# A change to a kernel

A Trainium2 kernel in raw Bass. Each change is traced through the code before it is run; then its result is given, and at the end why.

## The inputs

From the reference program:

~~~python
kernel_name = 'mk_gps_d1_gnn_r8_c30f04'
~~~

The reference program's inputs, by name, type and shape:

~~~text
x: float32 [1250, 512]
src: int32 [20000]
dst: int32 [20000]
L0_gnn_eps: float32 []
L0_gnn_W1: float32 [512, 1024]
L0_gnn_b1: float32 [1024]
L0_gnn_g1: float32 [1024]
L0_gnn_be1: float32 [1024]
L0_gnn_W2: float32 [1024, 512]
L0_gnn_b2: float32 [512]
L0_gnn_g2: float32 [512]
L0_gnn_be2: float32 [512]
L0_mix_Wq: float32 [512, 512]
L0_mix_bq: float32 [512]
L0_mix_Wk: float32 [512, 512]
L0_mix_bk: float32 [512]
L0_mix_Wv: float32 [512, 512]
L0_mix_bv: float32 [512]
L0_mix_Wp: float32 [512, 512]
L0_mix_bp: float32 [512]
L0_ffn_hash_proj: float32 [4, 512, 64]
L0_ffn_W1: float32 [64, 512, 256]
L0_ffn_W2: float32 [64, 256, 512]
~~~

## The kernel

This version passes the check below. Parts that the changes do not touch are left out, as marked.

~~~python
import concourse.bass as bass
from concourse import mybir
from contextlib import ExitStack
F32 = mybir.dt.float32
I32 = mybir.dt.int32
U32 = mybir.dt.uint32
BF16 = mybir.dt.bfloat16
F16 = mybir.dt.float16
F32R = mybir.dt.float32r
ALU = mybir.AluOpType
ACT = mybir.ActivationFunctionType
AX = mybir.AxisListType
N = 1250
NT = 10
D = 512
# ... lines 16 to 24 left out
NX, NY = 9, 6
# ... lines 26 to 28 left out
def rows(i):
    return min(128, N - 128 * i)
# ... lines 31 to 44 left out
def front_schedule():
# ... lines 46 to 63 left out
    for i in range(NT):
        k = begin + pair * i
        xt = k - (3.0 if i else 1.5)
# ... lines 67 to 121 left out
    for t in range(8):
        at(last + 4.4 + 2.6 * t, "w1h", t)
        at(last + 5.4 + 2.6 * t, "w1l", t)
# ... lines 125 to 146 stand in the diff
        for b in banks:
            filled[b] += 1
        plan[key] = [(b, filled[b]) for b in banks]
    mix, nb = 0, 0
    for step in order:
        kind = step[0]
        if kind == "xt":
# ... lines 154 to 172 left out
        elif kind in ("flag", "z"):
# ... lines 174 to 176 left out
        elif kind in ("m", "p"):
# ... lines 178 to 196 left out
    for step in expert_order():
# ... lines 198 to 200 left out
def expert_order():
    order = [("tr", 0)]
    for r in range(32):
        order += [("tr", r + 1)] if r + 1 < 32 else []
        order.append(("up", r))
        order += [("down", r - 1)] if r >= 2 else []
        order.append(("hid", r))
        order += [("down", 0)] if r == 0 else []
    return order + [("down", 31)]
def gnn_mix_moe(nc, x_in, edg_in, chk_in, low_in, w1g, w2g, wqkvp, hp_in, vec_in, brow_in, cst_in, we_in, out):
# ... lines 211 to 217 stand in the diff
        def sem(name):
            return ctx.enter_context(nc.semaphore("s_" + name))
        mm, transpose = nc.tensor.matmul, nc.tensor.transpose
        V, A, G = nc.vector, nc.scalar, nc.gpsimd
# ... lines 222 to 228 left out
        def big(first, size):
            return BIG1[:, first:first + size] if first < SPLIT else BIG2[:, first - SPLIT:first - SPLIT + size]
# ... lines 231 to 233 left out
        def by(ap, k):
            return ap.rearrange("p (k n) -> p k n", k=k)
        XA = sb("XA", [128, NT, D])
        CST = sb("CST", [128, 743])
        VEC = sb("VEC", [128, 45])
        XG4 = sb("XG4", [128, D])
        KSUM = sb("KSUM", [128, D])
        KVB = sb("KVB", [128, 4, 128])
        KSB = sb("KSB", [128, 4, 128])
# ... lines 243 to 250 left out
        ST = sb("ST", [128, NT, 6])
        MV = sb("MV", [128, NT, 2])
        RR = sb("RR", [128, NT])
        NM = sb("NM", [128, NT])
# ... lines 255 to 265 left out
        PS = ctx.enter_context(nc.psum_tensor("PS", [128, 8, 512], F32))
# ... lines 267 to 276 left out
        XT0, XN0, AT0, QT0, KK0, TM0, RW0, BR0, OH0 = 0, 10000, 20240, 27896, 32896, 34944, 36992, 41088, 42112
# ... lines 278 to 302 left out
        ZR = [XG4[:, 0:418], KVB[:, :, :].rearrange("p r e -> p (r e)")[:, 0:418], XG4[:, 0:418]]
        ML, MH = by(rounded(AT0, 2048), 4), by(rounded(AT0 + 2048, 2048), 4)
        MHf = MH.bitcast(F32)
        W1, W1L, W1H = by(big(XN0, 4096), 8), by(rounded(XN0, 4096), 8), by(rounded(XN0 + 4096, 4096), 8)
        W1Hf = W1H.bitcast(F32)
        W2, W2L, W2H = by(big(KK0, 4096), 8), by(rounded(KK0, 4096), 8), by(rounded(RW0, 4096), 8)
        W2Hf = W2H.bitcast(F32)
        H1AT = [QT0 + N * t for t in range(4)] + [AT0 + N * t for t in range(4)]
        H1, H1L = [big(a, N) for a in H1AT], [rounded(a, N) for a in H1AT]
        H1HAT = [AT0 + 4 * N, AT0 + 5 * N, BR0, BR0 + N, SPLIT - N, XN0, XN0 + 4096, XN0 + N]
# ... lines 313 to 319 stand in the diff
        OHW = big(TM0 + 512, 256)
# ... lines 321 to 334 stand in the diff
            return S1[:, off[0] - n:off[0]]
        IOTAQ = scr(64).bitcast(F16)
        BEFORE = scr(16).rearrange("p (a b) -> p a b", a=4)
        SAME = scr(20)
        MX, IR, RANK = scr(40), scr(40), scr(40)
        PICK = scr(80).rearrange("p (i k h) -> p i k h", i=NT, k=2)
        REST = scr(20)
        SEL = scr(10).bitcast(BF16)
# ... lines 343 to 348 stand in the diff
        OHE = RT[:, 0:640].bitcast(BF16).rearrange("p (i k e) -> p i k e", i=NT, k=2)
        PRD = RT[:, 640:1920].rearrange("p (i k e) -> p i k e", i=NT, k=2)
# ... lines 351 to 354 left out
        RT5 = [RT[:, q:q + D] for q in range(0, 4608, D)]
        XG = [TM2[:, 0, :], TM2[:, 1, :], TM2[:, 2, :], XG4[:, :], *RT5[0:NX - 4]]
        HG = S1[:, 900:1412].rearrange("p (s d) -> p s d", s=2)
# ... lines 358 to 366 stand in the diff
        HALVED = [NPR, 31]
        def slot(e):
            return e if e < NR else slot(2 * ((e - NR) // 2) + (e - NR) % 2)
        order = front_schedule()
        plan = bank_plan(order)
        ro = expert_order()
        def at_of(key):
            return plan[key][0]
        full = [sem(f"full{b}") for b in range(8)]
        moved = [sem(f"moved{b}") for b in range(8)]
        sd_row = [sem(f"d_row{i}") for i in range(NT)]
# ... lines 378 to 386 stand in the diff
         s_phi, s_ksum, s_g, s_ope, s_qr, s_qe, s_q, s_atr, s_agg, s_hth, s_htl, s_qz, s_qzl,
         s_kvt, s_mh) = (
# ... lines 389 to 400 stand in the diff
        EX = big(20240, 2048)
        L2 = big(22288, 20 * M2).rearrange("p (a q) -> p a q", a=20)
        R2F = big(24336, 20 * NEXP).rearrange("p (a e) -> p a e", a=20)
        V2 = big(26384, NEXP)[0:M2, :]
        V3 = big(26448, NEXP)[0:M2, :]
        T2 = big(26512, NEXP)[0:M2, :].bitcast(I32)
        S2 = big(26576, NEXP)[0:M2, :].bitcast(I32)
        IT, IS = big(26640, 1)[0:M2, :].bitcast(I32), big(26641, 1)[0:M2, :].bitcast(I32)
# ... lines 409 to 412 left out
        def stored(sems, last, n):
            return [(sems[q % n], 16 * (q // n + 1)) for q in range(max(0, last - n + 1), last + 1)]
# ... lines 415 to 419 left out
        def end_of_experts(eng):
# ... lines 421 to 423 left out
            for sm, value in stored(sd_ys, 31, NY):
                eng.wait_ge(sm, value)
        def tensor(pe):
# ... lines 427 to 435 left out
            for step in order:
# ... lines 437 to 470 left out
                elif kind == "ks":
                    b, use = bank(step)
                    pe.wait_ge(s_ksum, NT)
                    mm(PS[:, b, :], KVB[:, 0, :], KSUM[:, :], start=True, stop=True).then_inc(full[b], 1)
# ... lines 475 to 535 left out
                elif kind == "zb":
# ... lines 537 to 543 left out
                    for r in range(4):
                        b, use = plan[step][r]
                        g = slice(32 * r, 32 * r + 32)
                        mm(PS[:, b, 0:w], SELB[g, :], ZR[c][g, 0:w], start=True, stop=True).then_inc(full[b], 1)
# ... lines 548 to 563 left out
                elif kind == "m":
# ... lines 565 to 568 left out
                    mm(PS[:, b, :], KVB[:, r, :], WP[:, r, :], start=True, stop=True).then_inc(full[b], 1)
# ... lines 570 to 580 left out
            for t in range(8):
                for c, (o, w) in enumerate(CH):
                    b, use = bank(("h1", t, c))
                    if c == 0:
                        pe.wait_ge(s_w1s, t + 1)
# ... lines 586 to 600 left out
            for t in range(4):
                f = slice(128 * t, 128 * t + 128)
                for ks in (range(4), range(4, 8)):
                    for c, (o, w) in enumerate(CH):
# ... lines 605 to 607 left out
                        for k in ks:
                            if t == 0 and c == 0:
                                pe.wait_ge(s_w2s, k + 1)
                                pe.wait_ge(s_h1s, k + 1)
                            ins = products(PS[:, b, 0:w], W2H[:, k, f], W2L[:, k, f], H1H[k][:, o:o + w], H1L[k][:, o:o + w],
                                           k == 0, k == 7)
                        if ks[0] == 4:
                            ins.then_inc(full[b], 1)
                if t:
# ... lines 617 to 623 stand in the diff
                    ins.then_inc(full[b], 1)
            rows_of_x(3)
            for step in route_order():
                kind = step[0]
                if kind in ("lgp", "lgt"):
                    i, n, g = step[1], rows(step[1]), step[1] // 4
                    if kind == "lgp":
                        b, use = bank(("lg", i))
                        bh, uh = at_of("hpm")
                        pe.wait_ge(moved[bh], uh)
                    b, use = at_of(("lg", i))
# ... lines 635 to 641 stand in the diff
                    i, n, (b, use) = step[1], rows(step[1]), bank(step)
                    bx, ux = at_of(("xat", 3, i // 4))
                    pe.wait_ge(moved[bx], ux)
                    for k in range(4):
                        ins = transpose(PS[0:n, b, 128 * k:128 * k + 128], H2[:, k, 128 * i:128 * i + n], IDN)
                    ins.then_inc(full[b], 1)
            pe.wait_ge(s_pool, 3)
            pe.wait_ge(s_ohs, 2)
            b, use = bank("below0")
            mm(PS[:, b, 0:512], TRIB[:, :], OHS[:, 0:8, :], start=True, stop=False)
# ... lines 652 to 658 left out
            mm(PS[:, b, 64:128], ONEB[:, :], OHS[:, 0, :], start=False, stop=True).then_inc(full[b], 1)
            b, use = bank("slots")
            pe.wait_ge(s_par, 6)
            for j in range(20):
                if j % 10 == 0:
                    pe.wait_ge(s_lq, j // 10 + 1)
# ... lines 665 to 671 left out
            for step in ro:
# ... lines 673 to 675 left out
                if kind == "tr":
                    pe.wait_ge(sd_xg[r % NX], 16 * (r // NX + 1))
                    for k in range(4):
                        ins = transpose(PS[:, b, 128 * k:128 * k + 128], XG[r % NX][:, 128 * k:128 * k + 128], IDN)
                elif kind == "up":
                    bt, ut = at_of(("tr", r))
                    pe.wait_ge(moved[bt], ut)
                    if r in HALVED:
                        pe.wait_ge(sd_half, 32 * (HALVED.index(r) + 1))
# ... lines 685 to 711 left out
        def vector(dve):
            done = [0]
            def link(ins):
                done[0] += 1
                ins.then_inc(s_link, 1)
                dve.wait_ge(s_link, done[0])
# ... lines 718 to 720 left out
            dve.wait_ge(s_pool, 1)
            for step in order:
                kind = step[0]
                if kind == "prep" and step[1] == 0:
# ... lines 725 to 731 left out
                    V.scalar_tensor_tensor(KEYF, KBI, float(WIN), REL, ALU.mult, ALU.add).then_inc(s_key, 1)
# ... lines 733 to 797 left out
                elif kind == "ata":
# ... lines 799 to 802 left out
                    if g:
                        bp, up = at_of(("at", g - 1))
# ... lines 805 to 902 left out
            def norm(t, s, m, key, buf, gam, bet):
# ... lines 904 to 915 left out
                V.tensor_tensor(m[:, 7:8], bet, m[:, 6:7], ALU.subtract).then_inc(s_nb, 1)
            for t in range(8):
                if t >= 2:
                    dve.wait_ge(s_relu, t - 1)
# ... lines 920 to 925 left out
                V.tensor_tensor(W2L[:, t, :], W2[:, t, :], W2Hf[:, t, :], ALU.subtract).then_inc(s_w2s, 1)
                for q in ([t - 1] if t else []) + ([7] if t == 7 else []):
                    for c, (o, w) in enumerate(CH):
                        dve.wait_ge(s_h1h, 3 * q + c + 1)
                        ins = V.tensor_tensor(H1L[q][:, o:o + w], H1[q][:, o:o + w], H1Hf[q][:, o:o + w], ALU.subtract)
                    ins.then_inc(s_h1s, 1)
            def add_x(f):
                for g, (a, e) in enumerate(GROUPS):
# ... lines 934 to 936 left out
                    dve.wait_ge(s_relu, 9 + f if f < 3 else 12 + g)
                    V.tensor_tensor(H2[:, f, o:o + w], H2[:, f, o:o + w], PS[:, b, 0:w], ALU.add).then_inc(moved[b], 1)
            V.tensor_copy(TRIB[:, :], TRI).then_inc(s_ohs, 1)
# ... lines 940 to 947 left out
            for t in range(4):
                if t >= 2:
                    dve.wait_ge(s_relu, 8 + t - 1)
# ... lines 951 to 953 left out
                if t == 1:
                    b, use = at_of("hpm")
                    dve.wait_ge(full[b], use)
                    V.tensor_tensor(HP, HP, PS[:, b, 0:256].unsqueeze(1).broadcast_to([128, 4, 256]),
                                    ALU.subtract).then_inc(moved[b], 1)
            V.memset(LG[96:128, 36:40, :], 0.0).then_inc(s_lgz, 1)
            add_x(3)
            def pick():
# ... lines 962 to 974 left out
                V.scalar_tensor_tensor(SEL.rearrange("p (i k) -> p i k", i=NT), REST.rearrange("p (i k) -> p i k", i=NT), -1.0,
                                       VAL.unsqueeze(2).broadcast_to([128, NT, 2]), ALU.mult, ALU.add).then_inc(s_sel, 1)
                dve.wait_ge(s_sel, 1)
# ... lines 978 to 982 left out
                V.tensor_tensor(OHS, OHE[:, :, 0, :], OHE[:, :, 1, :], ALU.add).then_inc(s_ohs, 1)
                link(V.tensor_copy(SELI, SEL))
                V.tensor_scalar(ODDI, SELI, 1, None, ALU.bitwise_and).then_inc(s_sel, 1)
                dve.wait_ge(s_sel, 2)
                V.tensor_scalar(SELI, SELI, 1, None, ALU.arith_shift_right).then_inc(s_sel, 1)
                pairs = SEL.rearrange("p (i k) -> p i k", i=NT)
                V.tensor_tensor(SAME.rearrange("p (i k) -> p i k", i=NT)[:, :, 1:2], pairs[:, :, 0:1], pairs[:, :, 1:2],
                                ALU.is_equal).then_inc(s_sel, 1)
                dve.wait_ge(s_sel, 3)
                link(V.tensor_copy(PAIR, SELI))
                V.tensor_tensor(RP, IOTA[:, 0:32].unsqueeze(1).broadcast_to([128, 20, 32]),
                                PAIR.unsqueeze(2).broadcast_to([128, 20, 32]), ALU.is_equal).then_inc(s_sel, 1)
            for step in route_order():
                kind = step[0]
                if kind == "am":
# ... lines 998 to 1002 left out
                    link(V.tensor_reduce(MX[:, m].unsqueeze(2), LG[:, m, :], AX.X, ALU.max))
                    eq = EQB[:, 0:4 * (e - a), :]
# ... lines 1005 to 1024 stand in the diff
                b, use = at_of(f"below{q}")
                before = PS[:, b, 0:64 * (e - i)].rearrange("p (i e) -> p i e", e=NEXP).unsqueeze(2).broadcast_to(
                    [128, e - i, 2, NEXP])
                dve.wait_ge(full[b], use)
                V.tensor_tensor(PRD[:, i:e, :, :], OHE[:, i:e, :, :], before, ALU.mult).then_inc(moved[b], 1)
                dve.wait_ge(moved[b], use)
            link(V.tensor_reduce(RAW.unsqueeze(2), PRD.rearrange("p i k e -> p (i k) e"), AX.X, ALU.add))
            dve.wait_ge(s_par, 4)
            link(V.tensor_tensor(QS, RAW, SIGN, ALU.mult))
            link(V.tensor_tensor(QP, QS, BASE, ALU.add))
            for h in range(2):
                hs = slice(10 * h, 10 * h + 10)
                V.tensor_tensor(LQ[:, hs, :], IOTAQ.unsqueeze(1).broadcast_to([128, 10, 128]),
                                QP[:, hs].unsqueeze(2).broadcast_to([128, 10, 128]), ALU.is_equal).then_inc(s_lq, 1)
# ... lines 1039 to 1042 left out
            link(V.tensor_scalar(VIDX[:, 1, :], PS[:, b, 0:32], 0.5, 8192.0, ALU.is_lt, ALU.mult))
            V.scalar_tensor_tensor(SCIDX[:, :], PS[:, b, 0:32], -1.0, VIDX[:, 1, :], ALU.add, ALU.add).then_inc(moved[b], 1)
            dve.wait_ge(moved[b], use)
            V.tensor_scalar(TIDX[:, :], SCIDX[:, :], 1, None, ALU.arith_shift_right).then_inc(s_tidx, 1)
            b, use = at_of("most")
            dve.wait_ge(full[b], use)
# ... lines 1049 to 1054 stand in the diff
                    dve.wait_ge(full[b], use)
                    if r >= 2:
# ... lines 1057 to 1062 stand in the diff
                        dve.wait_ge(sd_ys[r % NY], 16 * (r // NY))
                    V.tensor_copy(YS[r % NY], PS[:, b, :]).then_inc(moved[b], 1)
            end_of_experts(dve)
# ... lines 1066 to 1076 stand in the diff
            act.dma_start(CST[:, :], cst_in[:, 0:743]).then_inc(sd_cst, 16)
            act.dma_start(WK, wqkvp[0].rearrange("(k p) n -> p k n", p=128)).then_inc(sd_w["k"], 16)
            act.dma_start(VEC[:, :], vec_in[:, :]).then_inc(sd_vec, 16)
# ... lines 1080 to 1084 left out
            for step in order:
                kind = step[0]
                if kind == "sq":
                    q = slice(*BATCH[step[1]])
                    act.wait_ge(s_st, BATCH[step[1]][1])
                    if step[1] == 0:
                        act.wait_ge(s_pool, 2)
                    A.activation(RR[:, q], MV[:, q, 1], ACT.Sqrt, bias=EPS[:, 0:1]).then_inc(s_sq, 1)
                elif kind == "xn":
                    i, n = step[1], rows(step[1])
                    act.wait_ge(s_rr, 1 + sum(i >= b for _, b in BATCH[:-1]))
                    A.activation(XN[0:n, i, :], XA[0:n, i, :], ACT.Identity, bias=NM[0:n, i:i + 1],
                                 scale=RR[0:n, i:i + 1]).then_inc(s_xn, 1)
                elif kind == "xtc":
# ... lines 1099 to 1101 left out
                    A.copy(XT[:, :, 128 * i:128 * i + n], pv).then_inc(moved[b], 1)
                elif kind == "xh":
                    i, n = step[1], rows(step[1])
                    act.wait_ge(s_xn, i + 1)
                    A.copy(XNH[0:n, i, :], XN[0:n, i, :]).then_inc(s_xh, 1)
                elif kind == "oh" and SRC_ON_ACT[step[1]]:
# ... lines 1108 to 1122 left out
                    A.activation(SRCOH[:, g % OHG, 0:m, :], DIF[:, d0:d0 + m, :], ACT.Relu, bias=ONE,
                                 scale=-1.0).then_inc(s_soa, 1)
                elif kind == "kexp":
# ... lines 1126 to 1130 left out
                    A.activation(w, u, ACT.Relu, bias=ONE[0:n, :], scale=-1.0).then_inc(s_kr, 1)
                    act.wait_ge(s_kr, i + 1)
                    A.activation(w, w, ACT.Exp, scale=-1.0).then_inc(s_ke, 1)
                elif kind == "gts":
                    for k in range(4):
# ... lines 1136 to 1139 left out
                        A.copy(GTS[:, k, :], PS[:, b, :]).then_inc(moved[b], 1)
                elif kind == "qact":
# ... lines 1142 to 1151 left out
                    A.activation(e1, PS[:, b, 0:w], ACT.Relu, bias=NBQ[:, r:r + 1], scale=-1.0).then_inc(s_qr, 1)
                    A.activation(QT[:, r, o:o + w], PS[:, b, 0:w], ACT.Identity, bias=BQ1[:, r:r + 1]).then_inc(moved[b], 1)
                    act.wait_ge(s_qr, m + 1)
                    A.activation(e1, e1, ACT.Exp, scale=-1.0).then_inc(s_qe, 1)
                elif kind == "conv":
# ... lines 1157 to 1163 left out
                    A.copy(ATR[j % 3][:, 0:w], AT16[:, i, o:o + w]).then_inc(s_atr, 1)
                elif kind == "qzh":
# ... lines 1166 to 1168 left out
                    A.copy(QZH[:, r, o:o + w], QT[:, r, o:o + w]).then_inc(s_qz, 1)
                elif kind == "hth":
# ... lines 1171 to 1173 left out
                    A.copy(HTH[:, f, o:o + w], XT[:, f, o:o + w]).then_inc(s_hth, 1)
                elif kind == "mh":
                    r, (b, use) = step[1], at_of(("m", step[1]))
                    act.wait_ge(full[b], use)
                    A.copy(MH[:, r, :], PS[:, b, :]).then_inc(s_mh, 1)
                elif kind == "w1h":
# ... lines 1180 to 1182 left out
                    A.copy(W1H[:, t, :], W1[:, t, :]).then_inc(s_w1h, 1)
            def norm(t, m, buf):
                act.wait_ge(s_nv, t + 1)
                A.activation(m[:, 3:4], m[:, 2:3], ACT.Sqrt).then_inc(s_ns, 1)
                act.wait_ge(s_nb, t + 1)
                for a, e in GROUPS if t == 11 else [(0, NT)]:
                    part = buf[:, 128 * a:min(128 * e, N)]
                    A.activation(part, part, ACT.Relu, bias=m[:, 7:8], scale=m[:, 5:6]).then_inc(s_relu, 1)
            for t in range(8):
                for c, (o, w) in enumerate(CH):
                    b, use = at_of(("h1", t, c))
                    act.wait_ge(full[b], use)
                    A.activation(H1[t][:, o:o + w], PS[:, b, 0:w], ACT.Identity, bias=b1[:, t:t + 1]).then_inc(moved[b], 1)
                norm(t, BMV[:, t % 2, :], H1[t])
                for q in ([t - 1] if t else []) + ([7] if t == 7 else []):
                    act.wait_ge(s_relu, q + 1)
# ... lines 1199 to 1201 left out
                    for c, (o, w) in enumerate(CH):
                        A.copy(H1H[q][:, o:o + w], H1[q][:, o:o + w]).then_inc(s_h1h, 1)
            for t in range(4):
                for c, (o, w) in enumerate(CH):
                    b, use = at_of(("h2", t, c))
                    act.wait_ge(full[b], use)
                    A.activation(H2[:, t, o:o + w], PS[:, b, 0:w], ACT.Identity, bias=b2[:, t:t + 1]).then_inc(moved[b], 1)
                norm(8 + t, BMV[:, t % 2, :], H2[:, t, :])
            for step in route_order():
                kind = step[0]
                if kind == "lgc":
                    i, n, (b, use) = step[1], rows(step[1]), at_of(("lg", step[1]))
# ... lines 1214 to 1239 stand in the diff
                if kind == "tr":
                    act.wait_ge(full[b], use)
                    if r >= 2:
                        bu, uu = at_of(("up", r - 2))
                        act.wait_ge(full[bu], uu)
                    A.copy(XTT[s][:, :], PS[:, b, :]).then_inc(moved[b], 1)
                elif kind == "up":
                    act.wait_ge(full[b], use)
# ... lines 1248 to 1254 stand in the diff
                full_act(act)
            for i in range(NT):
# ... lines 1257 to 1264 stand in the diff
            G.memset(MV[:, :, :], 1.0).then_inc(s_pool, 1)
            G.memset(big(AT0, 6390), 0.0)
            G.memset(EPS[:, :], 1e-5).then_inc(s_pool, 1)
            G.memset(ONEB[:, :], 1.0).then_inc(s_pool, 1)
            G.memset(KVB[:, 0, :], 1.0).then_inc(s_pool, 1)
            for step in order:
                kind = step[0]
                if kind == "phi":
                    i, n = step[1], rows(step[1])
                    u = PHI[i % 4][0:n, :]
                    pool.wait_ge(s_phi, i + 1)
                    if i == 0:
                        G.tensor_copy(KSUM[:, :], u).then_inc(s_ksum, 1)
                    else:
                        pool.wait_ge(s_ksum, i)
                        G.tensor_tensor(KSUM[0:n, :], KSUM[0:n, :], u, ALU.add).then_inc(s_ksum, 1)
                elif kind == "wide":
                    pool.wait_ge(s_key, NKEY["flag"])
                    far = pool.value_load(FLAGI[0:1, 0:1], min_val=0, max_val=2000)
                    with pool.If(far >= WIN):
                        wide_pool(pool)
            b, use = at_of(("m", 3))
# ... lines 1287 to 1292 stand in the diff
                                     bounds_check=N - 1, oob_is_err=False).then_inc(sd_xg[r % NX], 16)
            def scatter_pair(r):
                b, use = at_of(("down", r))
                pool.wait_ge(moved[b], use)
                G.indirect_dma_start(out=y_d[:, :], out_offset=bass.IndirectOffsetOnAxis(ap=SCIDX[:, r:r + 1], axis=0),
# ... lines 1298 to 1300 left out
            def chain(ins):
                step[0] += 1
                ins.then_inc(s_par, 1)
                pool.wait_ge(s_par, step[0])
            pool.wait_ge(s_sel, 4)
            chain(G.tensor_copy(ODD, ODDI))
            chain(G.tensor_scalar(SIGN, ODD, -2.0, 1.0, ALU.mult, ALU.add))
            chain(G.tensor_tensor(BASE, SAME, SIGN, ALU.mult))
            chain(G.tensor_tensor(BASE, BASE, ODD, ALU.subtract))
            pool.wait_ge(s_sel, 5)
# ... lines 1311 to 1318 stand in the diff
                gather_pair(r)
            b, use = at_of("slots")
            pool.wait_ge(moved[b], use)
            pool.wait_ge(sd_yz, 16 * 20)
            for r in range(32):
# ... lines 1324 to 1329 stand in the diff
            scatter_pair(31)
            end_of_experts(pool)
            most = pool.value_load(FLAGI[0:1, 1:2], min_val=0, max_val=2 * N)
            with pool.If(most >= 64):
                full_pool(pool)
        def sync(sp):
            def load_expert(e):
                sp.dma_start(ring[slot(e)], we_in[e]).then_inc(sd_we[e // 2 % NPR], 16)
            def load_half(e, h):
                sp.dma_start(ring[slot(e)][:, 1024 * h:1024 * h + 1024],
                             we_in[e][:, 1024 * h:1024 * h + 1024]).then_inc(sd_we[e // 2 % NPR] if h else sd_half, 16)
            sp.dma_start(EDG[:, :, :], edg_in.rearrange("p (a t) -> p a t", a=2)).then_inc(sd_edg, 16)
            sp.dma_start(CHK[:, 0:2, :], chk_in.rearrange("p (a t) -> p a t", a=2)).then_inc(sd_edg, 16)
            for i in range(NT):
                n = rows(i)
                sp.dma_start(XA[0:n, i, :], x_in[128 * i:128 * i + n, :]).then_inc(sd_row[i], 16)
                if i == 2:
                    sp.dma_start(LOROW[:, :], low_in[:, 0:NG]).then_inc(sd_edg, 16)
                    sp.dma_start(FRWi, low_in[:, NG:NG + ET]).then_inc(sd_edg, 16)
            sp.wait_ge(s_q, 12)
            sp.dma_start(WV, wqkvp[1].rearrange("(k p) n -> p k n", p=128)).then_inc(sd_w["v"], 16)
            sp.wait_ge(s_key, NKEY["flag"])
            for b, use in plan["agg", 2]:
                sp.wait_ge(full[b], use)
# ... lines 1354 to 1356 left out
            sp.dma_start(big(XN0, 4096), w1g[:, :]).then_inc(sd_w1, 16)
            b, use = at_of(("kvt",))
            sp.wait_ge(full[b], use)
            sp.dma_start(W2, w2g.rearrange("(k p) n -> p k n", p=128)).then_inc(sd_w2, 16)
            sp.wait_ge(s_pool, 5)
            for i in range(20):
                n = min(128, 2 * N - 128 * i)
                sp.dma_start(y_d[128 * i:128 * i + n, :], ZERO[0:n, :]).then_inc(sd_yz, 16)
            b, use = at_of(("h1", 7, 2))
            sp.wait_ge(full[b], use)
            sp.dma_start(HP, hp_in.rearrange("(k p) n -> p k n", p=128)).then_inc(sd_hp, 16)
            load_expert(0)
            load_expert(1)
            b, use = at_of(("h2", 3, 2))
# ... lines 1371 to 1382 stand in the diff
                if r == NPR:
                    b, use = at_of(("up", 0))
                    sp.wait_ge(full[b], use)
                    load_half(2 * r, 0)
                    load_half(2 * r + 1, 0)
                b, use = at_of(("down", r - NPR))
                sp.wait_ge(full[b], use)
# ... lines 1390 to 1395 left out
                    load_expert(2 * r + 1)
            b, use = at_of(("down", 26))
# ... lines 1398 to 1404 stand in the diff
                full_sp(sp)
            for i in range(NT):
                n = rows(i)
                sp.dma_start(YL[0:n, i, :, :], yv[128 * i:128 * i + n, :, :]).then_inc(sd_row[i], 16)
        def wide_dve(eng):
            n = [0]
            def link(ins):
                n[0] += 1
                ins.then_inc(ra["dve"], 1)
                eng.wait_ge(ra["dve"], n[0])
            for i in range(NT):
                m = rows(i)
                V.tensor_tensor(XNF[0:m, i, :], XNLf[0:m, i, :], XNHf[0:m, i, :], ALU.add).then_inc(ra["x"], 1)
            for i in range(NT):
# ... lines 1419 to 1421 left out
                V.tensor_scalar(XT[:, :, 128 * i:128 * i + m], pv, OPE[:, 0:1], None, ALU.mult).then_inc(ra["u"], 1)
            eng.wait_ge(ra["u"], NT)
            with eng.Fori(0, ET) as i:
                n[0] = 0
                link(V.tensor_copy(DC[:, 0:1], DSTC[:, bass.ds(i, 1)]))
                V.tensor_copy(IC[:, 0:1], SRCC[:, bass.ds(i, 1)]).then_inc(ra["idx"], 1)
                for q in range(5):
# ... lines 1429 to 1431 left out
                    if q == 4:
                        eng.sem_clear(ra["sum"])
                    win = XT[:, :, 250 * q:250 * q + 250].rearrange("p (b f) w -> p b f w", b=2)
                    add = PS[:, 4:6, 0:500].rearrange("p b (f w) -> p b f w", f=2)
                    link(V.tensor_tensor(win, add, win, ALU.add))
                eng.sem_clear(ra["dve"])
            n[0] = 0
            link(V.tensor_copy(HTH, XT))
            V.tensor_tensor(HTL, XT, HTHf, ALU.subtract).then_inc(ra["end"], 1)
            eng.sem_clear(ra["dve"])
        def wide_sp(eng):
# ... lines 1443 to 1447 left out
            eng.wait_ge(ra["end"], 1)
        def wide_pool(eng):
            eng.wait_ge(ra["s"], 16 * NT)
            with eng.Fori(0, ET):
                eng.wait_ge(ra["idx"], 1)
                eng.sem_clear(ra["idx"])
                G.indirect_dma_start(out=GXW, out_offset=None, in_=xn_d[:, :],
                                     in_offset=bass.IndirectOffsetOnAxis(ap=IC[:, 0:1], axis=0)).then_inc(fu["xg"], 16)
                eng.drain().then_inc(ra["row"], 1)
        def wide_pe(eng):
# ... lines 1458 to 1466 left out
            with eng.Fori(0, ET):
                eng.wait_ge(ra["row"], 1)
                eng.sem_clear(ra["row"])
                for q in range(5):
                    eng.wait_ge(ra["one"], q + 1)
                    if q == 4:
                        eng.sem_clear(ra["one"])
# ... lines 1474 to 1477 left out
            eng.wait_ge(ra["end"], 1)
        def take(eng, name, value):
            eng.wait_ge(fu[name], value)
            eng.sem_clear(fu[name])
        def full_dve(eng):
            n = [0]
            def link(ins):
                n[0] += 1
                ins.then_inc(fu["dve"], 1)
                eng.wait_ge(fu["dve"], n[0])
# ... lines 1488 to 1493 left out
            V.memset(DC[:, 0:1], 0.0).then_inc(fu["tab"], 1)
# ... lines 1495 to 1498 left out
            link(V.tensor_scalar(T2, T2, 1, None, ALU.arith_shift_right))
            link(V.tensor_scalar(V3, V2, 0.5, 8192.0, ALU.is_lt, ALU.mult))
            link(V.scalar_tensor_tensor(V3, V2, -1.0, V3, ALU.add, ALU.add))
            link(V.tensor_copy(S2, V3))
            eng.sem_clear(fu["dve"])
            with eng.Fori(0, NEXP) as e:
                n[0] = 0
                link(V.tensor_copy(IT, T2[:, bass.ds(e, 1)]))
                link(V.tensor_copy(IS, S2[:, bass.ds(e, 1)]))
# ... lines 1508 to 1513 stand in the diff
                take(eng, "down", 1)
                V.tensor_copy(YS[0][0:M2, :], PS[0:M2, 4, :]).then_inc(fu["yc"], 1)
                take(eng, "sc", 1)
            V.memset(DC[:, 1:2], 0.0).then_inc(fu["end"], 1)
        def full_pool(eng):
            with eng.Fori(0, NEXP):
                take(eng, "idx", 1)
                G.indirect_dma_start(out=XG[0][0:M2, :], out_offset=None, in_=xx_d[:, :],
                                     in_offset=bass.IndirectOffsetOnAxis(ap=IT, axis=0)).then_inc(fu["xg"], 16)
                eng.drain().then_inc(fu["row"], 1)
                take(eng, "yc", 1)
                G.indirect_dma_start(out=y_d[:, :], out_offset=bass.IndirectOffsetOnAxis(ap=IS, axis=0),
                                     in_=YS[0][0:M2, :], in_offset=None, bounds_check=2 * N - 1,
                                     oob_is_err=False).then_inc(fu["ys"], 16)
                eng.drain().then_inc(fu["sc"], 1)
        def full_sp(eng):
            with eng.Fori(0, NEXP) as e:
                take(eng, "load", 1)
                eng.dma_start(EX[:, :], we_in[bass.ds(e, 1), :, :].rearrange("a p n -> (a p) n")).then_inc(fu["w"], 16)
            take(eng, "end", 1)
        def full_act(eng):
            with eng.Fori(0, NEXP):
                take(eng, "gelu", 1)
                A.activation(HT[:, 0, 0:2 * M2], PS[:, 2, 0:2 * M2], ACT.Gelu).then_inc(fu["hid"], 1)
        def full_pe(eng):
            take(eng, "tab", 1)
            for j in range(20):
# ... lines 1541 to 1547 stand in the diff
                last.then_inc(fu["xt"], 1)
                take(eng, "xc", 1)
                take(eng, "w", 16)
                for f2 in range(2):
                    for k in range(4):
                        last = mm(PS[:, 2, M2 * f2:M2 * f2 + M2], EX[:, 256 * k + 128 * f2:256 * k + 128 * f2 + 128],
                                  XTT[0][:, 128 * k:128 * k + M2], start=(k == 0), stop=(k == 3))
                last.then_inc(fu["gelu"], 1)
                take(eng, "hid", 1)
# ... lines 1557 to 1559 left out
                last.then_inc(fu["down"], 1)
# ... lines 1561 to 1583 left out
def kernel(**inputs):
# ... lines 1585 to 1620 left out
    ins, args = {}, []
    for name, a in arrays.items():
        a = np.ascontiguousarray(a)
        ins[f"in_{name}"] = a
        args.append(nc.dram_tensor(f"in_{name}", a.shape, _mybir.dt.from_np(a.dtype), kind="ExternalInput").ap())
# ... lines 1626 to 1629 left out
~~~

## The check

Each version is built for the chip and then run in the instruction-level simulator with its race detector on. The run must end, and the outputs must be finite and agree with the reference within bounds. A version can fail by a data race, a semaphore race, a deadlock, NaN or inf, wrong values, a read of memory that it has not written, or a refusal by the build. The simulator fills memory that was never written with NaN and refuses most reads of bytes that still belong to an earlier tile. The race detector takes semaphore waits and drains, with what follows from them, as order. Queue order serves between TensorE's matmuls and transposes, except in the row-tile case below; on another engine it does not order a compute instruction's write after an earlier compute instruction's read, whatever the distance. It also counts as data races, when nothing orders them, two engines on one PSUM bank and 32-partition quadrant, reads included; two matmuls from different row tiles of one tiling mode into one bank and quadrant; and two Pool instructions in which different Q7 cores both read or both write the same 16 partitions, the cores being counted from each operand's start partition. A wait on an engine's compute instruction covers its earlier compute instructions. Most reads of SBUF or PSUM bytes last written under another tensor's name are refused, padding included.

## Change 1, to the kernel above

~~~diff
--- before.py
+++ after.py
@@ -125,22 +125,16 @@
     return [step for _, _, step in sorted(due)]
 GROUPS = [(0, 4), (4, 8), (8, NT)]
 ARGMAX = [(0, 6), (6, NT)]
-STATS = [(0, 6), (6, NT)]
 def route_order():
     order = [("lgp", i) for i in range(5)]
-    for i in range(6):
-        order += [("rt", i), ("lgt", i)] if i < 5 else [("lgp", i), ("lgt", i), ("rt", i)]
-        order += [("lgc", i), ("xac", i), ("sta", i)]
-    order += [("rv", 0), ("am", 0)]
-    for i in (6, 7):
+    for i in range(NT):
+        order += [("lgp", i)] if i >= 5 else []
+        order += [("lgt", i), ("lgc", i)]
+        order += [("am", 0)] if i == 5 else []
+    order.append(("am", 1))
+    for i in range(NT):
         order += [("rt", i), ("xac", i)]
-    for i in range(6, NT):
-        order += [("lgp", i), ("lgt", i), ("lgc", i)]
-    order += [("rs", 0), ("sta", 6), ("sta", 7), ("am", 1)] + [("nrm", i) for i in range(4)]
-    for i in (8, 9):
-        order += [("rt", i), ("xac", i)]
-    order += [("pick",), ("nrm", 4), ("nrm", 5), ("sta", 8), ("sta", 9), ("rv", 1), ("rs", 1)]
-    return order + [("nrm", i) for i in range(6, NT)]
+    return order + [("pick",)]
 def bank_plan(order):
     filled, plan = [0] * 8, {}
     def fill(key, *banks):
@@ -211,7 +205,6 @@
     xn_d = nc.dram_tensor("xn_rows", [N, D], F32, kind="Internal").ap()
     xx_d = nc.dram_tensor("xx_rows", [N, D], F32, kind="Internal").ap()
     y_d = nc.dram_tensor("y_rows", [2 * N, D], F32, kind="Internal").ap()
-    xa_d = nc.dram_tensor("xa_rows", [8 * 128, D], F32, kind="Internal").ap()
     with ExitStack() as ctx:
         def sb(name, shape, dt=F32):
             return ctx.enter_context(nc.sbuf_tensor(name, shape, dt))
@@ -313,7 +306,8 @@
         H1H = [rounded(a, N) for a in H1HAT]
         H1Hf = [a.bitcast(F32) for a in H1H]
         H2 = by(big(XT0, 5000), 4)
-        HP = by(big(XT0 + 5000, 1024), 4)
+        HPX = by(big(XT0 + 5000, 1028), 4)
+        HP = HPX[:, :, 0:256]
         ZERO = KVB[:, :, :].rearrange("p r e -> p (r e)")
         XNF = XN
         GXW = big(TM0, 512)
@@ -321,14 +315,13 @@
         IOTAW = IOTA[:, 0:250]
         TM2 = by(big(40720, 2048), 4)
         RB = big(42768, 1152)
-        XX = [TM2[:, 0, :], XG4[:, :], *(a[:, :, :].rearrange("p r e -> p (r e)") for a in (KSB, KVB))]
         RT = big(XT0, 4608)
         LG = big(41232, 2560).rearrange("p (a e) -> p a e", a=4 * NT)
         WIN1, WIN2 = (big(43792 + 160 * q, 160).rearrange("p (i a b) -> p i a b", i=NT, a=4) for q in range(2))
         IOTB, REV = big(44112, 32).bitcast(BF16), big(44144, 32).bitcast(BF16)
         AHL = big(44176, 20).bitcast(BF16)
         AHI, ALO = AHL[:, 0:20], AHL[:, 20:40]
-        S1 = big(18312, 1928)
+        S1 = big(18316, 1924)
         off = [0]
         def scr(n):
             off[0] += n
@@ -343,6 +336,10 @@
         SELI, ODDI = scr(20).bitcast(I32), scr(20).bitcast(I32)
         ODD, SIGN, BASE, PAIR = scr(20), scr(20), scr(20), scr(20)
         RAW, POSf, QS = scr(20), scr(20), scr(20)
+        NM2, RSTD, VHX = scr(NT), scr(32), scr(32)
+        BSX = scr(12).rearrange("p (j a) -> p j a", j=2)
+        MVX = scr(4).rearrange("p (j a) -> p j a", j=2)
+        SHX, NWT = scr(2).bitcast(I32), scr(2)
         QP = scr(10).bitcast(F16)
         OHS = scr(320).bitcast(BF16).rearrange("p (i e) -> p i e", i=NT)
         EQB = scr(768).bitcast(BF16).rearrange("p (a e) -> p a e", e=NEXP)
@@ -358,9 +355,9 @@
         HT = TM2[:, 3, :].rearrange("p (s d) -> p s d", s=2)
         XTT = [a[:, :, :].rearrange("p r e -> p (r e)") for a in (KSB, KVB)]
         YS = [RB[:, 0:512], RB[:, 512:1024], *RT5[NX - 4:NX + NY - 6]]
-        YL = big(6024, 10240).rearrange("p (i a d) -> p i a d", i=NT, a=2)
+        YL = big(6028, 10240).rearrange("p (i a d) -> p i a d", i=NT, a=2)
         yv = y_d.rearrange("(t a) d -> t a d", a=2)
-        ring = [big(q, 2048) for q in [6024, 16264, *range(8072, 14217, 2048), *range(20240, 38673, 2048)]]
+        ring = [big(q, 2048) for q in [6028, 16268, *range(8076, 14221, 2048), *range(20240, 38673, 2048)]]
         ring += [XA[:, 4 * q:4 * q + 4, :].rearrange("p i d -> p (i d)") for q in range(2)]
         NR = len(ring)
         NPR = NR // 2
@@ -378,9 +375,8 @@
         sd_edg, sd_cst, sd_vec, sd_brow, sd_w1, sd_hp, sd_w2, sd_yz, sd_out = (
             sem("d_" + n) for n in ("edg", "cst", "vec", "brow", "w1", "hp", "w2", "yz", "out"))
         sd_w = {n: sem("d_w" + n) for n in "kvqp"}
-        sd_xxs = [sem(f"d_xxs{q}") for q in range(4)]
         sd_we = [sem(f"d_we{q}") for q in range(NPR)]
-        sd_half, sd_xas, sd_xal = sem("d_half"), sem("d_xas"), sem("d_xal")
+        sd_half, sd_xx, sd_xal = sem("d_half"), sem("d_xx"), sem("d_xal")
         sd_xg = [sem(f"d_xg{q}") for q in range(NX)]
         sd_ys = [sem(f"d_ys{q}") for q in range(NY)]
         (s_pool, s_key, s_dif, s_oh, s_soa, s_sod, s_koh, s_st, s_sq, s_rr, s_xn, s_xh, s_xl, s_res0, s_kr, s_ke,
@@ -389,12 +385,12 @@
             sem(n) for n in ("pool", "key", "dif", "oh", "soa", "sod", "koh", "st", "sq", "rr", "xn", "xh", "xl", "res0",
                              "kr", "ke", "phi", "ksum", "g", "ope", "qr", "qe", "q", "atr",
                              "agg", "hth", "htl", "qz", "qzl", "kvt", "mh"))
-        (s_link, s_w1h, s_w1s, s_w2s, s_nv, s_ns, s_nb, s_relu, s_h1h, s_h1s, s_rv, s_rs, s_nrm, s_nrm2, s_sel, s_par, s_lgz, s_ohs, s_lq,
+        (s_link, s_w1h, s_w1s, s_w2s, s_nv, s_ns, s_nb, s_relu, s_h1h, s_h1s, s_xst, s_rstd, s_nm, s_sel, s_par, s_lgz, s_ohs, s_lq,
          s_tidx, s_res, s_most) = (
-            sem(n) for n in ("link", "w1h", "w1s", "w2s", "nv", "ns", "nb", "relu", "h1h", "h1s", "rv", "rs", "nrm", "nrm2", "sel",
+            sem(n) for n in ("link", "w1h", "w1s", "w2s", "nv", "ns", "nb", "relu", "h1h", "h1s", "xst", "rstd", "nm", "sel",
                              "par", "lgz", "ohs", "lq", "tidx", "res", "most"))
         fu = {n: sem("fu_" + n) for n in
-              ("load", "idx", "w", "row", "xt", "xc", "up", "gelu", "down", "yc", "sc", "xg", "ys", "hid", "dve", "tab", "end")}
+              ("load", "idx", "w", "row", "xt", "xc", "up", "gelu", "down", "yc", "sc", "xg", "ys", "hid", "dve", "tab", "end", "nrm")}
         ra = {n: sem("ra_" + n) for n in ("one", "sum", "end", "x", "t", "u", "s")}
         ra.update({n: fu[n] for n in ("idx", "row", "dve")})
         M2 = CAP - 64
@@ -617,7 +613,7 @@
                     rows_of_x(t - 1)
                 if t == 1:
                     pe.wait_ge(sd_hp, 16)
-                    pe.wait_ge(s_pool, 6)
+                    pe.wait_ge(s_pool, 7)
                     b, use = bank("hpm")
                     for k in range(4):
                         ins = mm(PS[:, b, 0:256], XG4[:, 0:128], HP[:, k, :], start=(k == 0), stop=(k == 3))
@@ -635,7 +631,7 @@
                     for t in range(3) if kind == "lgp" else (3,):
                         bx, ux = at_of(("xat", t, g))
                         pe.wait_ge(moved[bx], ux)
-                        ins = mm(PS[0:n, b, 0:256], H2[:, t, 128 * i:128 * i + n], HP[:, t, :], start=(t == 0), stop=(t == 3))
+                        ins = mm(PS[0:n, b, 0:257], H2[:, t, 128 * i:128 * i + n], HPX[:, t, :], start=(t == 0), stop=(t == 3))
                     if kind == "lgt":
                         ins.then_inc(full[b], 1)
                 elif kind == "rt":
@@ -1005,20 +1001,6 @@
                     link(V.tensor_tensor(eq, LG[:, m, :], MX[:, m].unsqueeze(2).broadcast_to(wide), ALU.is_equal))
                     link(V.tensor_tensor(eq, eq, REV.unsqueeze(1).broadcast_to(wide), ALU.mult))
                     link(V.tensor_reduce(IR[:, m].unsqueeze(2), eq, AX.X, ALU.max))
-                elif kind == "sta":
-                    i, n, (b, use) = step[1], rows(step[1]), at_of(("rt", step[1]))
-                    dve.wait_ge(moved[b], use)
-                    link(V.bn_stats(ST[0:n, i, :], XA[0:n, i, :]))
-                    V.bn_aggr(MV[0:n, i, :], ST[0:n, i, :]).then_inc(s_st, 1)
-                elif kind == "rv":
-                    a, e = STATS[step[1]]
-                    dve.wait_ge(s_st, NT + e)
-                    V.tensor_scalar(RR[:, a:e], MV[:, a:e, 1], 1e-5, None, ALU.add).then_inc(s_rv, 1)
-                elif kind == "rs":
-                    a, e = STATS[step[1]]
-                    dve.wait_ge(s_rs, step[1] + 1)
-                    link(V.reciprocal(RR[:, a:e], RR[:, a:e]))
-                    V.scalar_tensor_tensor(NM[:, a:e], MV[:, a:e, 0], -1.0, RR[:, a:e], ALU.mult, ALU.mult).then_inc(s_nrm, 1)
                 elif kind == "pick":
                     pick()
             for q, (i, e) in enumerate(((0, 8), (8, NT))):
@@ -1049,6 +1031,29 @@
             V.tensor_reduce(FLAG[0:1, 1:2], PS[0:1, b, 0:128], AX.X, ALU.max).then_inc(moved[b], 1)
             dve.wait_ge(moved[b], use)
             V.tensor_copy(FLAGI[0:1, 1:2], FLAG[0:1, 1:2]).then_inc(s_res, 1)
+            def spread(p):
+                for j in range(2):
+                    r = 2 * p + j
+                    dve.wait_ge(sd_xg[r % NX], 16 * (r // NX + 1))
+                    V.bn_stats(BSX[:, j, :], XG[r % NX]).then_inc(s_xst, 1)
+                    dve.wait_ge(s_xst, r + 1)
+                    ins = V.bn_aggr(MVX[:, j, :], BSX[:, j, :])
+                link(ins)
+                link(V.tensor_scalar(VHX[:, 2 * p:2 * p + 2], MVX[:, :, 1], 1e-5, 0.5, ALU.add, ALU.mult))
+            def root(p):
+                v, y = VHX[:, 2 * p:2 * p + 2], RSTD[:, 2 * p:2 * p + 2]
+                link(V.tensor_scalar(SHX, v.bitcast(I32), 1, None, ALU.arith_shift_right))
+                link(V.tensor_scalar(y.bitcast(I32), SHX, -1.0, float(0x5f3759df - 2 ** 22 - 2 ** 31), ALU.mult, ALU.add))
+                for q in range(3):
+                    link(V.tensor_tensor(NWT, y, y, ALU.mult))
+                    link(V.tensor_tensor(NWT, NWT, v, ALU.mult))
+                    ins = V.scalar_tensor_tensor(y, NWT, 1.5, y, ALU.subtract, ALU.mult)
+                    if q < 2:
+                        link(ins)
+                ins.then_inc(s_rstd, 1)
+            spread(0)
+            root(0)
+            spread(1)
             for step in ro:
                 kind, r, (b, use) = step[0], step[1], at_of(step)
                 if kind == "hid":
@@ -1057,6 +1062,10 @@
                         bd, ud = at_of(("down", r - 2))
                         dve.wait_ge(full[bd], ud)
                     V.tensor_copy(HT[:, r % 2, :], PS[:, b, 0:256]).then_inc(moved[b], 1)
+                    if r % 2 == 0 and r // 2 + 1 < 16:
+                        root(r // 2 + 1)
+                    elif r % 2 == 1 and r // 2 + 2 < 16:
+                        spread(r // 2 + 2)
                 elif kind == "down":
                     dve.wait_ge(full[b], use)
                     if r >= NY:
@@ -1066,11 +1075,14 @@
             most = dve.value_load(FLAGI[0:1, 1:2], min_val=0, max_val=2 * N)
             with dve.If(most >= 64):
                 full_dve(dve)
+            dve.wait_ge(s_nm, NT)
+            link(V.tensor_scalar(NM2, NM[:, :], -2.0, None, ALU.mult))
             for i in range(NT):
                 n = rows(i)
                 dve.wait_ge(sd_row[i], 32)
                 dve.wait_ge(sd_xal, 32)
-                link(V.tensor_tensor(YL[0:n, i, 0, :], YL[0:n, i, 0, :], YL[0:n, i, 1, :], ALU.add))
+                link(V.scalar_tensor_tensor(YL[0:n, i, 0, :], YL[0:n, i, 0, :], NM2[0:n, i:i + 1], YL[0:n, i, 1, :], ALU.add,
+                                            ALU.add))
                 V.scalar_tensor_tensor(YL[0:n, i, 0, :], YL[0:n, i, 0, :], 0.5, XA[0:n, i, :], ALU.mult,
                                        ALU.add).then_inc(s_res, 1)
         def scalar(act):
@@ -1214,26 +1226,15 @@
                     if i == NT - 1:
                         act.wait_ge(s_lgz, 1)
                     act.wait_ge(full[b], use)
+                    A.copy(NM[0:n, i:i + 1], PS[0:n, b, 256:257]).then_inc(s_nm, 1)
                     A.copy(LG[0:n, 4 * i:4 * i + 4, :].rearrange("p h e -> p (h e)"), PS[0:n, b, 0:256]).then_inc(moved[b], 1)
                 elif kind == "xac":
                     i, n, (b, use) = step[1], rows(step[1]), at_of(("rt", step[1]))
                     act.wait_ge(full[b], use)
-                    A.copy(XA[0:n, i, :], PS[0:n, b, :]).then_inc(moved[b], 1)
-                elif kind == "rs":
-                    a, e = STATS[step[1]]
-                    act.wait_ge(s_rv, step[1] + 1)
-                    A.activation(RR[:, a:e], RR[:, a:e], ACT.Sqrt).then_inc(s_rs, 1)
-                elif kind == "nrm":
-                    i, n = step[1], rows(step[1])
-                    if i == 0:
-                        act.wait_ge(sd_yz, 16 * 20)
-                    act.wait_ge(s_nrm, 1 + (i >= STATS[0][1]))
-                    if i >= 4:
-                        act.wait_ge(sd_xxs[i % 4], 16 * (i // 4))
-                    A.activation(XX[i % 4][0:n, :], XA[0:n, i, :], ACT.Identity, bias=NM[0:n, i:i + 1],
-                                 scale=RR[0:n, i:i + 1]).then_inc(s_nrm2, 1)
-                    act.wait_ge(s_nrm2, i + 1)
-                    act.dma_start(xx_d[128 * i:128 * i + n, :], XX[i % 4][0:n, :]).then_inc(sd_xxs[i % 4], 16)
+                    act.wait_ge(s_nm, NT)
+                    A.activation(XA[0:n, i, :], PS[0:n, b, :], ACT.Identity, bias=NM[0:n, i:i + 1]).then_inc(moved[b], 1)
+                    act.wait_ge(moved[b], use)
+                    act.dma_start(xx_d[128 * i:128 * i + n, :], XA[0:n, i, :]).then_inc(sd_xx, 16)
             for step in ro:
                 kind, r, (b, use) = step[0], step[1], at_of(step)
                 s = r % 2
@@ -1248,7 +1249,8 @@
                     if r >= 2:
                         bh, uh = at_of(("hid", r - 2))
                         act.wait_ge(full[bh], uh)
-                    A.activation(HG[:, s, :], PS[:, b, 0:256], ACT.Gelu).then_inc(moved[b], 1)
+                    act.wait_ge(s_rstd, r // 2 + 1)
+                    A.activation(HG[:, s, :], PS[:, b, 0:256], ACT.Gelu, scale=RSTD[:, r:r + 1]).then_inc(moved[b], 1)
             end_of_experts(act)
             most = act.value_load(FLAGI[0:1, 1:2], min_val=0, max_val=2 * N)
             with act.If(most >= 64):
@@ -1257,8 +1259,7 @@
                 n = rows(i)
                 act.wait_ge(s_res, 1 + i + 1)
                 act.dma_start(out[128 * i:128 * i + n, :], YL[0:n, i, 0, :]).then_inc(sd_out, 16)
-            for sm, value in stored(sd_xxs, NT - 1, 4):
-                act.wait_ge(sm, value)
+            act.wait_ge(sd_xx, 16 * NT)
             act.wait_ge(sd_yz, 16 * 20)
             act.wait_ge(sd_out, 16 * NT)
         def gpsimd(pool):
@@ -1287,6 +1288,9 @@
             pool.wait_ge(full[b], use)
             G.memset(ZERO, 0.0).then_inc(s_pool, 1)
             G.memset(XG4[:, 0:128], 1.0 / D).then_inc(s_pool, 1)
+            b, use = at_of(("h1", 7, 2))
+            pool.wait_ge(full[b], use)
+            G.memset(HPX[:, :, 256:257], -1.0 / D).then_inc(s_pool, 1)
             def gather_pair(r):
                 G.indirect_dma_start(out=XG[r % NX], out_offset=None, in_=xx_d[:, :],
                                      in_offset=bass.IndirectOffsetOnAxis(ap=TIDX[:, r:r + 1], axis=0),
@@ -1311,8 +1315,7 @@
             chain(G.tensor_tensor(RPH, RP, AHI.unsqueeze(2).broadcast_to([128, 20, 32]), ALU.mult))
             chain(G.tensor_tensor(RPL, RP, ALO.unsqueeze(2).broadcast_to([128, 20, 32]), ALU.mult))
             pool.wait_ge(s_tidx, 1)
-            for sm, value in stored(sd_xxs, NT - 1, 4):
-                pool.wait_ge(sm, value)
+            pool.wait_ge(sd_xx, 16 * NT)
             b, use = at_of("slots")
             pool.wait_ge(full[b], use)
             for r in range(NX):
@@ -1324,6 +1327,7 @@
                 if r + NX < 32:
                     b, use = at_of(("tr", r))
                     pool.wait_ge(full[b], use)
+                    pool.wait_ge(s_xst, r + 1)
                     gather_pair(r + NX)
                 if r != 1:
                     scatter_pair(max(r - 1, 0))
@@ -1371,12 +1375,9 @@
             sp.wait_ge(full[b], use)
             for e in range(2, NR - 2):
                 load_expert(e)
-            for i in range(8):
-                b, use = at_of(("rt", i))
-                sp.wait_ge(moved[b], use)
-                sp.dma_start(xa_d[128 * i:128 * i + 128, :], XA[:, i, :]).then_inc(sd_xas, 16)
-            sp.wait_ge(sd_xas, 16 * 8)
-            sp.wait_ge(s_nrm2, 8)
+            sp.wait_ge(sd_xx, 16 * NT)
+            for q in range(2):
+                sp.wait_ge(sd_xg[q], 16)
             load_expert(NR - 2)
             load_expert(NR - 1)
             for r in range(NPR, 32):
@@ -1398,7 +1399,7 @@
             sp.wait_ge(full[b], use)
             for q in range(2):
                 sp.dma_start(XA[:, 4 * q:4 * q + 4, :],
-                             xa_d[512 * q:512 * q + 512, :].rearrange("(i p) d -> p i d", p=128)).then_inc(sd_xal, 16)
+                             xx_d[512 * q:512 * q + 512, :].rearrange("(i p) d -> p i d", p=128)).then_inc(sd_xal, 16)
             end_of_experts(sp)
             most = sp.value_load(FLAGI[0:1, 1:2], min_val=0, max_val=2 * N)
             with sp.If(most >= 64):
@@ -1508,6 +1509,19 @@
                 eng.sem_clear(fu["dve"])
                 V.memset(DC[:, 0:1], 0.0).then_inc(fu["load"], 1)
                 V.memset(DC[:, 1:2], 0.0).then_inc(fu["idx"], 1)
+                take(eng, "row", 1)
+                link(V.bn_stats(BSX[0:M2, 0, :], XG[0][0:M2, :]))
+                link(V.bn_aggr(MVX[0:M2, 0, :], BSX[0:M2, 0, :]))
+                v, y, sh, t = VHX[0:M2, 0:1], RSTD[0:M2, 0:1], SHX[0:M2, 0:1], NWT[0:M2, 0:1]
+                link(V.tensor_scalar(v, MVX[0:M2, 0, 1:2], 1e-5, 0.5, ALU.add, ALU.mult))
+                link(V.tensor_scalar(sh, v.bitcast(I32), 1, None, ALU.arith_shift_right))
+                link(V.tensor_scalar(y.bitcast(I32), sh, -1.0, float(0x5f3759df - 2 ** 22 - 2 ** 31), ALU.mult, ALU.add))
+                for q in range(3):
+                    link(V.tensor_tensor(t, y, y, ALU.mult))
+                    link(V.tensor_tensor(t, t, v, ALU.mult))
+                    link(V.scalar_tensor_tensor(y, t, 1.5, y, ALU.subtract, ALU.mult))
+                eng.sem_clear(fu["dve"])
+                V.tensor_scalar(XG[0][0:M2, :], XG[0][0:M2, :], y, None, ALU.mult).then_inc(fu["nrm"], 1)
                 take(eng, "xt", 1)
                 V.tensor_copy(XTT[0][:, :].rearrange("p (k n) -> p k n", k=4)[:, :, 0:M2],
                               PS[:, 0, :].rearrange("p (k n) -> p k n", k=4)[:, :, 0:M2]).then_inc(fu["xc"], 1)
@@ -1541,7 +1555,7 @@
                 last = mm(PS[0:M2, 0, 0:NEXP], L2[:, j, :], R2F[:, j, :], start=(j == 0), stop=(j == 19))
             last.then_inc(fu["up"], 1)
             with eng.Fori(0, NEXP):
-                take(eng, "row", 1)
+                take(eng, "nrm", 1)
                 for k in range(4):
                     last = nc.tensor.transpose(PS[:, 0, 128 * k:128 * k + M2], XG[0][0:M2, 128 * k:128 * k + 128],
                                                IDN[0:M2, 0:M2])
~~~

### Trace

1. Hunks, in order.
 - `route_order`: all `lgp/lgt/lgc` come first, then `am`, then all `rt/xac`, then `pick`; `sta`, `rv`, `rs`, `nrm` and `STATS` go.
 - `xa_d` is dropped.
 - `HPX` is 4 x 257 at 5000..6028.
 - `XX` is dropped. `S1` starts at 18316, and `YL` and `ring` shift by 4.
 - New scratch: `NM2, RSTD, VHX, BSX, MVX, SHX, NWT`.
 - Semaphores: `sd_xxs`, `sd_xas`, `s_rv`, `s_rs`, `s_nrm`, `s_nrm2` out; `sd_xx`, `s_xst`, `s_rstd`, `s_nm`, `fu["nrm"]` in.
 - PE: `s_pool` 7 and 257-column logits.
 - DVE: `spread`/`root` and a new output formula.
 - ACT: `lgc` stores NM; `xac` centres XA and stores it to `xx_d`; Gelu takes a scale.
 - Pool: a memset of column 256, waits on `sd_xx` and `s_xst`.
 - SP: waits and the reload from `xx_d`. Full path: normalisation added.

2. Arithmetic. Column 256 holds -1/512, so `PS[0:n, b, 256:257]` is minus the row mean. XA becomes x - mean. The output is 0.5*(y0 + y1 - 2*NM) + XA, with -NM = mean, which restores x. In `root`, v = 0.5*(var+eps), and the seed constant subtracts 2**22 for the halving and 2**31 for the sign bit. Each round multiplies y by (v*y*y - 1.5), flipping the sign: negative seed, then +, -, +. Three rounds end positive. The fp32 rounding of the integer seed (about 64) is harmless.

3. Layout. Does the scratch still fit? Offsets: IOTAQ 64, BEFORE 80, SAME 100, MX/IR/RANK 220, PICK 300, REST 320, SEL 330, SELI/ODDI 370, ODD.. 450, RAW.. 510; new: NM2 520, RSTD 552, VHX 584, BSX 596, MVX 600, SHX 602, NWT 604; QP 614, OHS 934, EQB 1702. That is under 1924. Ring: 6028, 8076, 10124, 12172, 14220, 16268, ending at 18316 = start of S1; YL ends at 16268. HG = S1[900:1412] now overlaps the OHS tail 900..934. The printed OHS matmuls precede the expert loop on PE, and Gelu waits on `full` of a later "up" matmul, which covers them.

4. `HPX`. Pool's memsets count MV 1, EPS 2, ONEB 3, KVB 4, ZERO 5, XG4 6, HPX 7; `pe.wait_ge(s_pool, 7)` matches. The memset waits for h1(7,2), the same point as the HP load, and its bytes are columns 256 only, disjoint from the DMA's 0:256. 257 fp32 columns stay inside a bank of 512. DVE's HP subtraction leaves column 256 alone.

5. NM. ACT rewrites NM[:, i] in `lgc` after reading it as the `xn` bias. The `xh` step waits `s_xn, i + 1` on ACT, up to 10, so those reads are done. `xac` waits `s_nm` 10; all ten `lgc` precede `xac` in the new order, so no hang. DVE waits `s_nm` before NM2 and links NM2.

6. XA and `xx_d`. `xac` waits `moved[b]` before its store; ten stores give 160 on `sd_xx`, and every user waits for the whole 160, so partial counts do not matter. SP waits 160 before overwriting XA with ring loads. The `sd_xg[q] >= 16` waits for q = 0, 1 are met by the first gathers: gather 9 is issued only after tr 0 has waited the first 16.

7. `pick` writes OHE in RT, over H2. Whether it waits for rt 9 lies in left-out lines; the old order also left rt 8 and 9 unwaited on DVE before `pick` in the printed steps. Not decidable here.

8. `spread`/`root` counts. Row r raises `s_xst` to r + 1. Pool waits that before gather r + 9. Start: spread(0), root(0), spread(1). hid 0 runs root(1), so `s_rstd` is 2 for up 2; hid 1 runs spread(2) on rows 4, 5; hid 7 runs spread(5) on rows 10, 11, whose gathers are Pool's steps 1 and 2; hid 28 runs root(15), reaching 16 for up 30. MVX, VHX, SHX, NWT and y are all separated by `link`; the unlinked last `scalar_tensor_tensor` is covered by the SHX link of the next root, ahead of the NWT write. No cycle appears.

9. Removed waits. The old ACT code held `if i == 0: act.wait_ge(sd_yz, 16 * 20)` in `nrm`. What did it protect? `ZERO = KVB[...]` is the source of SP's twenty `sp.dma_start(y_d[...], ZERO[0:n, :]).then_inc(sd_yz, 16)`. The old XX[3] was KVB, and `XTT = [... for a in (KSB, KVB)]`, so XTT[1] is KVB too. XTT[1] is first written by ACT at tr 1: `act.wait_ge(full[b], use)` then `A.copy(XTT[s][:, :], PS[:, b, :])`, with no extra wait since r < 2.

10. Is that write still after the zero stores' reads by another path? Working back: full of tr 1 comes from PE, which waits `sd_xg[1] >= 16`. Gather 1 is issued by Pool after `s_tidx`, `sd_xx` 160 and the full of "slots". Pool's own `pool.wait_ge(sd_yz, 16 * 20)` stands after the loop of NX = 9 gathers, so it does not precede gather 1. Formerly `sd_xxs` carried the order, since ACT stored xx rows only after its `sd_yz` wait. Now `sd_xx` stores follow `moved` of rt alone. SP never waits `sd_yz` in its printed lines; it only issues later DMAs (HP, experts) on the same queue.

11. Could the later HP load's `sd_hp`, waited by PE, stand for the stores? The Trainium skill's DMA page says completion is not FIFO per issuing engine, and that a later DMA's semaphore says nothing about an earlier one's other engines. The only other printed `sd_yz` wait is ACT's at the very end. DVE reaches tr 1 through no printed `sd_yz` wait either. Left-out lines on PE and DVE could hold one, though nothing printed there names `y_d` or ZERO.

12. Remaining places. `fu["nrm"]` replaces "row" on PE, and DVE takes "row"; one set per trip, balanced. `full_dve` sits under `most >= 64`. The XA reload covers rows 0..1023 from `xx_d`, already centred, as the formula needs.

13. Weighing: arithmetic, space and counts close. The fault met first is at tr 1: ACT overwrites KVB (XTT[1]) while SP's zero-fill DMAs may still read it as ZERO, with no semaphore between them. It holds on every schedule for an order-based detector, even where the stores finish long before. Forecast: a data race on KVB.

Verdict before the run: it fails with a data race (chance of passing: 12 in 100).

### Result

The version produced NaN or inf.

~~~text
NonfiniteError: XG4 has 4794 nan elements, 7.3150634765625%
~~~

## Trying a fix

The message counts 4794 NaN elements in XG4, 7.315% of 128 x 512, which equals 51 rows of 94 columns. The printed on-chip writes reach columns 0:418 (`ZR`) and 0:128 (`XG4[:, 0:128]`), so 418:512 stay unwritten. Gather 3 fills XG[3] = XG4, but its unused lanes are out of range and skipped, likely 51 of them. `spread(1)` and tr 3 read the whole tile. The removed `XX[1] = XG4` store used to fill it; dropping `XX` set the fault off. A repair can initialise just those 94 columns before gather 3; Pool's existing memsets already stand there. Two orders lost with the removed steps need mending too: ACT's `sd_yz` wait before KVB becomes XTT[1] (steps 9 to 11), and DVE's waits on rt 0 to 7 before `pick` writes OHE over H2 (step 7), likely unsupplied by left-out lines.

~~~diff
--- before.py
+++ after.py
@@ -1003,4 +1003,6 @@
                     link(V.tensor_reduce(IR[:, m].unsqueeze(2), eq, AX.X, ALU.max))
                 elif kind == "pick":
+                    b, use = at_of(("rt", NT - 1))
+                    dve.wait_ge(full[b], use)
                     pick()
             for q, (i, e) in enumerate(((0, 8), (8, NT))):
@@ -1236,4 +1238,5 @@
                     act.wait_ge(moved[b], use)
                     act.dma_start(xx_d[128 * i:128 * i + n, :], XA[0:n, i, :]).then_inc(sd_xx, 16)
+            act.wait_ge(sd_yz, 16 * 20)
             for step in ro:
                 kind, r, (b, use) = step[0], step[1], at_of(step)
@@ -1288,4 +1291,5 @@
             pool.wait_ge(full[b], use)
             G.memset(ZERO, 0.0).then_inc(s_pool, 1)
+            G.memset(XG4[:, 418:512], 0.0)
             G.memset(XG4[:, 0:128], 1.0 / D).then_inc(s_pool, 1)
             b, use = at_of(("h1", 7, 2))
~~~

The memset gives skipped lanes finite bytes, and the counted memset after it, through PE and "slots", orders it before gather 3. The `s_pool` counts stay. The `sd_yz` wait rests on SP stores that need only `s_pool` 5; rt 9 needs nothing from `pick`, so neither wait closes a cycle. The other gather slots hold earlier finite data. The main risk is a race or a value error in the new root and scale path that the NaN hid. Chance of passing: 77 in 100.

The patched version passed the check.

The run confirms that initialising columns 418 to 511 cures the NaN; it was not run on a chip. No run tested the two waits alone. The `sd_yz` wait is surplus order, and DVE's wait guesses at left-out lines and holds all of `pick` behind rt 9. Corrections: "The printed on-chip writes reach columns 0:418" names a view whose writes are left out; SP's stores do not "need only `s_pool` 5", as SP first waits `s_q` 12 and kvt, among others.

## Why change 1 failed

The check's NaN fill decides, together with the code's `bounds_check=N - 1, oob_is_err=False`: an empty slot gives -1 + 8192 = 8191, shifted to 4095, above 1249, so the row keeps its old bytes. Before the change, the `nrm` activation for i = 1 wrote all 128 rows of `XX[1]` at full width before any gather.

The KVB order was not lost. Within one queue of one DMA engine, a later packet's write comes after an earlier packet's read. SP issues the 128-partition HP load after the zero stores, over all 16 engines, and PE waits `sd_hp` 16 before tr 1, so the reads of `ZERO` are over when ACT writes XTT[1].

On a chip the bytes would be stale, in slots that belong to no token. Whether a stale NaN could leave its slot through the transpose was not run.

The trace in hindsight. Step 1 noted "`XX` is dropped", and step 9 followed only `XX[3]`, KVB, for its removed wait. No step asked which writes `XX[1]`, `XG4`, lost. The printed `oob_is_err=False`, the 8192.0 marker and `XG4[:, 0:418]` showed the gap.

Step 1 put both `am` steps after all the `lgc`, but `("am", 0)` follows `lgc` 5; nothing later rests on it. The facts in step 10 hold, but the inference of step 11 and the race that step 13 forecast were false. The zero stores only read `ZERO`, so the hazard was a write after that read. Step 11 quoted the rule for completion, where the order of a later write after an earlier read on the same queue decides. The try took over that error: "Two orders lost with the removed steps need mending too" is false for KVB, and its `sd_yz` wait on ACT in the patched version mends nothing. For `pick`, step 7 rightly left the matter open; the try called the order likely missing, and the passing run does not settle it.

Step 13's "counts close" was also false for the branch under `most >= 64`, which step 12 passed over. In `full_dve`, two `link` calls bring `n[0]` to 2, then `eng.sem_clear(fu["dve"])` zeroes the semaphore without resetting `n[0]`. The first added `link`, on `bn_stats`, then waits for 3 while the semaphore holds 1, so the branch would hang. The patch leaves this in place; the passing run cannot have taken the branch.

To carry over. When a change removes a buffer alias or a write through it, check whether that write was what initialised bytes that are still read later, as in a gather target whose out-of-bounds rows are skipped, and compare the rows and columns still written with those read.
